# A change to a kernel

A Trainium2 kernel in raw Bass. Each change is traced through the code before it is run; then its result is given, and at the end why.

## The inputs

From the reference program:

~~~python
kernel_name = 'mk_adj_preln_d1_adj_r2_5029d9'
~~~

The reference program's inputs, by name, type and shape:

~~~text
x: float32 [2048, 256]
adj: int32 [2048, 2048]
nodemask: int32 [2048]
L0_gnn_h_target: float32 [2048, 256]
L0_gnn_ln1_scale: float32 [256]
L0_gnn_ln1_bias: float32 [256]
L0_gnn_Wq: float32 [256, 256]
L0_gnn_bq: float32 [256]
L0_gnn_Wk: float32 [256, 256]
L0_gnn_bk: float32 [256]
L0_gnn_Wv: float32 [256, 256]
L0_gnn_bv: float32 [256]
L0_gnn_Wo: float32 [256, 256]
L0_gnn_bo: float32 [256]
L0_gnn_ln2_scale: float32 [256]
L0_gnn_ln2_bias: float32 [256]
L0_gnn_W1: float32 [256, 1024]
L0_gnn_W2: float32 [1024, 256]
~~~

## The kernel

This version passes the check below. Parts that the changes do not touch are left out, as marked.

~~~python
from contextlib import ExitStack
import concourse.bass as bass
from concourse import mybir
F32 = mybir.dt.float32
F16 = mybir.dt.float16
BF16 = mybir.dt.bfloat16
I32 = mybir.dt.int32
ALU = mybir.AluOpType
ACT = mybir.ActivationFunctionType
P = 128
N = 2048
D = 256
H = 8
HD = D // H
F = 4 * D
NT = N // P
DC = D // P
FC = F // P
TB = 512
TT = TB // P
NTB = N // TB
HALF = N // 2
UNITS = NTB * H
STEPS = NT
PAIRS = 2 * TT
TILES = UNITS * STEPS
# ... lines 27 to 29 left out
RAMP = PAIRS
ROWS = 3 * HD
SHIFT_ROW = ROWS
# ... lines 33 to 37 left out
SHIFT_MAX = 65504.0
MEAN_W = 2.0 ** -11
# ... lines 40 to 66 stand in the diff
        return "qp", k + 1, QP_AT[r, s]
    if k > 0 and (r, s) in CT_AT:
        return "cT", k - 1, CT_AT[r, s]
    if k > 0 and (r, s) in WO_AT:
# ... lines 71 to 83 stand in the diff
def early_pair(e):
    return e // PAIRS, e % TT, e % PAIRS // TT
def pairs_at(u, j):
    if u == 0:
        first = RAMP + (2 * j if j < 6 else j + 6)
# ... lines 89 to 104 stand in the diff
    return i % 2, 1 + (k - 1) * TT + i // 2 + 1
def masks_dve(k, i):
    return PAIRS * k + i + 1
def gnn_kernel(nc, x, adj, nodemask, h_target, ln1_scale, ln1_bias, Wq, bq, Wk, bk, Wv, bv, Wo, bo,
               ln2_scale, ln2_bias, W1, W2, out):
    with ExitStack() as top:
# ... lines 111 to 114 left out
        def sem(name):
            return top.enter_context(nc.semaphore(name))
# ... lines 117 to 129 left out
        q_stage = sb("q_stage", [P, 2, DC, TB], F16)
# ... lines 131 to 140 left out
        shift = sb("shift", [P, TT, SHIFT_ROW + 1], F16)
# ... lines 142 to 161 left out
        LN1_G, LN1_B, BK, BQ, BO, BV, LN2_G, LN2_B, RES_B, Q_B = (cols[:, i, :] for i in range(10))
# ... lines 163 to 180 left out
        w1 = w_f32[:, 0:DC * F].rearrange("p (c n) -> p c n", c=DC)
# ... lines 182 to 184 left out
        xin = mask_nat[:, 0, :, :].rearrange("p t s -> p (t s)").bitcast(F32).rearrange("p (t d) -> p t d", d=D)
        rows2 = adj_in[:, :, :].bitcast(F32).rearrange("p b s -> p (b s)")[:, 0:2 * D].rearrange("p (k d) -> p k d", k=2)
# ... lines 187 to 192 left out
        early = [psum(f"early{i}", [P, HALF]) for i in range(2)]
        score = [psum(f"score{i}", [P, TB]) for i in range(2)]
        ctx = psum("ctx", [P, TB])
        aux = psum("aux", [P, TB])
        ctx_v = ctx[:, 0:TT * VW].rearrange("p (t w) -> p t w", w=VW)
        up = score
        row = [early[1][:, i * TB:i * TB + D] for i in range(2)]
        hp = [early[0][:, c * TB:(c + 1) * TB] for c in range(DC)]
# ... lines 201 to 206 stand in the diff
        dve_link, act_link, pool_link = sem("dve_link"), sem("act_link"), sem("pool_link")
        node_01, turned, node_ready, bc_ready, bc_done = sem("node_01"), sem("turned"), sem("node_ready"), sem("bc_ready"), sem("bc_done")
        negx_ready, z_done, var_z, std_done, rstd_done = sem("negx_ready"), sem("z_done"), sem("var_z"), sem("std_done"), sem("rstd_done")
        var_t, std_t_done, rstd_t_done = sem("var_t"), sem("std_t_done"), sem("rstd_t_done")
        xh_src, xh_tgt = sem("xh_src"), sem("xh_tgt")
        tp_ready, nT_done, nT_masked = sem("tp_ready"), sem("nT_done"), sem("nT_masked")
        kq_ready, kq_hi, kq_lo = sem("kq_ready"), sem("kq_hi"), sem("kq_lo")
        bias_mm, res_b, q_b = sem("bias_mm"), sem("res_b"), sem("q_b")
        v_ready, v_hi, v_lo = sem("v_ready"), sem("v_hi"), sem("v_lo")
        mask_dve = sem("mask_dve")
        early_ready, max_done = sem("early_ready"), sem("max_done")
        shift_ready = sem("shift_ready")
        score_ready, exp_done = sem("score_ready"), sem("exp_done")
        lo_sem = {"dve": sem("lo_dve"), "pool": sem("lo_pool")}
        ctx_done, ctx_out = sem("ctx_done"), sem("ctx_out")
        aux_ready, aux_done = sem("aux_ready"), sem("aux_done")
# ... lines 223 to 226 left out
        w_in, w_scaled, w_hi, w_lo = [sem(f"w_in{i}") for i in range(2)], sem("w_scaled"), sem("w_hi"), sem("w_lo")
        rows_in, xin_in = sem("rows_in"), sem("xin_in")
# ... lines 229 to 231 left out
        t1_done, m2_done, r_done = sem("t1_done"), sem("m2_done"), sem("r_done")
# ... lines 233 to 237 left out
        def adj_home(k, i):
# ... lines 239 to 244 stand in the diff
            return (score if i < 4 else (ctx, aux))[i % 2][:, :]
        def raw_of(k):
            return raw[:, k % 2, :].rearrange("p (t h w) -> p t h w", t=TT, h=H)
        def q_block(k):
            return qT[:, k % 2, :, :]
        def mask_ready(eng, k, h):
            eng.wait_ge(mask_dve, masks_dve(k, h * TT + TT - 1))
        def masks_free(eng, k):
# ... lines 253 to 259 stand in the diff
            @block.sync
            def _(sp):
                def rows(dram, c):
                    return dram[c * TB:(c + 1) * TB, :].rearrange("(t p) d -> p t d", p=P)
                def load_adj(k, i):
                    h, t = half_of(i)
                    slot, use = adj_use(k, i)
                    if k > 0:
                        kk, ii = (k, i - 2) if i >= 2 else (k - 1, i + PAIRS - 2)
                        sp.wait_ge(mask_dve, masks_dve(kk, ii))
                    sp.dma_start(adj_home(k, i), adj[k * TB + t * P:k * TB + (t + 1) * P, h * HALF:(h + 1) * HALF]).then_inc(
                        adj_here[slot], 16)
# ... lines 272 to 287 stand in the diff
                for i, v in enumerate((ln1_scale, ln1_bias, bk, bq, bo, bv, ln2_scale, ln2_bias)):
                    sp.dma_start(vec_r[DC * i:DC * (i + 1), :], v.rearrange("(c p) -> c p", p=P)).then_inc(vec_in, 16)
                sp.dma_start(wo[:, :, :], Wo.rearrange("(c p) n -> p c n", p=P)).then_inc(wo_in, 16)
                sp.dma_start(src[:, TT:2 * TT, :], rows(x, 1)).then_inc(x_in[1], 16)
                sp.dma_start(wq[:, :, :], Wq.rearrange("(c p) n -> p c n", p=P)).then_inc(wq_in, 16)
                sp.dma_start(src[:, 2 * TT:3 * TT, :], rows(x, 2)).then_inc(x_in[2], 16)
                sp.dma_start(wkv[:, 0, :, :], Wk.rearrange("(c p) n -> p c n", p=P)).then_inc(wk_in, 16)
                sp.dma_start(src[:, 3 * TT:4 * TT, :], rows(x, 3)).then_inc(x_in[3], 16)
                sp.dma_start(wkv[:, 1, :, :], Wv.rearrange("(c p) n -> p c n", p=P)).then_inc(wv_in, 16)
                for i in range(TT):
                    load_adj(0, i)
# ... lines 299 to 328 stand in the diff
                for i in range(4):
                    sp.wait_ge(stored[i], NT // 4 * 16)
            @block.tensor
            def _(pe):
                def mm(dst, w, m, start, stop, **more):
                    return nc.tensor.matmul(dst, w, m, start=start, stop=stop, **more)
# ... lines 335 to 347 left out
                def project(g):
# ... lines 349 to 351 left out
                        pe.wait_ge(nT_done, DC)
# ... lines 353 to 365 stand in the diff
                    if i == 0:
                        pe.wait_ge(bc_done, 2)
                        pe.wait_ge(wv_in, 16)
                    elif i in (2, 3):
                        pe.wait_ge(nT_done, DC * (len(GROUPS) - 1) + i - 1)
                    elif i in (4, 5):
                        pe.wait_ge(kq_lo, DC * (len(GROUPS) - 1) + i - 3)
                    elif i > 5:
                        pe.wait_ge(v_lo, i - 1)
                    for two in range(2):
                        n = 2 * i + two
                        for c in range(DC):
                            last = mm(bank[:, two * D:(two + 1) * D], nT[:, n // TT, c, n % TT * P:(n % TT + 1) * P],
                                      wkv[:, 1, c, :], c == 0, c == DC - 1)
                    last.then_inc(v_ready, 1)
                def early_scores(e, i):
                    u, t, half = early_pair(e)
                    k, h = divmod(u, H)
                    if i == 0:
# ... lines 385 to 391 stand in the diff
                            for c in (2 * half, 2 * half + 1):
# ... lines 393 to 400 stand in the diff
                    if i == 1:
                        last.then_inc(early_ready, 1)
                def scores(n):
                    u, m = divmod(n, STEPS)
                    k, h = divmod(u, H)
                    if m == 0:
                        pe.wait_ge(aux_done, AUX["shift", u] + 1)
# ... lines 408 to 420 left out
                    last.then_inc(score_ready, 1)
                def context(n):
                    u, m = divmod(n, STEPS)
                    if m == 0:
                        if u == 0:
# ... lines 426 to 432 stand in the diff
                            pe.wait_ge(mean_done, 2)
                        mm(ctx_v, dead_w[:, :], mean_v[:, head_of(u % H), 0:VW].unsqueeze(1).to_broadcast([P, TT, VW]), False, False,
                           skip_group_check=True)
                    v_h = v_sb[:, m, head_of(u % H), 0:VW]
                    for t in range(TT):
                        part = slice(t * P, (t + 1) * P)
                        mm(ctx_v[:, t, :], prob_hi(n % SLOTS)[:, part], v_h, m == 0 and t == 0, False, skip_group_check=True)
                        last = mm(ctx_v[:, t, :], prob_lo[:, n % SLOTS, part], v_h, False, m == STEPS - 1, skip_group_check=True)
                    last.then_inc(ctx_done, 1)
                def aux_free(job):
# ... lines 443 to 450 stand in the diff
                        last = mm(aux[0:SHIFT_ROW + 1, t * P:(t + 1) * P], shift[:, t, :], ident16[:, :], True, True)
                    last.then_inc(aux_ready, 1)
# ... lines 453 to 458 stand in the diff
                    last.then_inc(aux_ready, 1)
                def turn_context(k, c):
                    pe.wait_ge(cn_done, TT * (k + 1))
                    aux_free(("cT", k, c))
                    for t in range(TT):
                        last = nc.tensor.transpose(aux[:, t * P:(t + 1) * P], cnorm[:, t, c * P:(c + 1) * P], ident32[:, :])
                    last.then_inc(aux_ready, 1)
                def out_row(k, t):
                    if t % 2 == 0:
                        aux_free(("wo", k, t // 2))
                    dst = aux[:, t % 2 * D:(t % 2 + 1) * D]
                    for c in range(DC):
                        mm(dst, cT[:, c, t * P:(t + 1) * P], wo[:, c, :], c == 0, False, skip_group_check=True)
                    for c in range(DC):
                        last = mm(dst[:, c * P:(c + 1) * P], nTq[:, k % 2, c, t * P:(t + 1) * P], ident32[:, :], False,
                                  c == DC - 1, skip_group_check=True)
                    if t % 2 == 1:
                        last.then_inc(aux_ready, 1)
# ... lines 477 to 493 left out
                def up_bias():
                    pe.wait_ge(w_in[0], 16)
                    aux_free(("bf", 0))
                    for f in range(FC):
                        for c in range(DC):
                            last = mm(aux[:, f:f + 1], w1[:, c, f * P:(f + 1) * P], LN2_B[:, c:c + 1], c == 0, c == DC - 1)
                    last.then_inc(aux_ready, 1)
# ... lines 501 to 532 left out
                values(1)
# ... lines 534 to 548 stand in the diff
                for u in range(UNITS):
                    k, r = divmod(u, H)
                    for s in range(STEPS):
# ... lines 552 to 555 left out
                        for e in todo[:-1]:
                            if s % 2 == 0:
                                for i in range(2):
                                    early_scores(e, i)
                        for e in todo[-1:]:
# ... lines 561 to 568 stand in the diff
                            for c in range(DC):
# ... lines 570 to 577 stand in the diff
                        if k > 0:
                            if (r, s) in CT_AT:
                                turn_context(k - 1, CT_AT[r, s])
# ... lines 581 to 600 left out
                def down_products(k):
# ... lines 602 to 604 left out
                    for t in range(TT):
# ... lines 606 to 608 left out
                        part = slice(t * P, (t + 1) * P)
# ... lines 610 to 613 left out
                def turn_block(k):
                    for c in range(DC):
                        if k > 1:
                            pe.wait_ge(h_lo, DC * (k - 2) + c + 1)
                        else:
                            pe.wait_ge(max_done, UNITS * PAIRS)
                        turn_normed(k, c, hp[c]).then_inc(hp_ready, 1)
                for f in range(FC):
# ... lines 622 to 635 stand in the diff
                        up_products(k, f)
# ... lines 637 to 641 left out
            def _(act):
# ... lines 643 to 649 left out
                def rectify(c):
                    act.wait_ge(negx_ready, c + 1)
                    for t in range(TT):
                        n = c * TT + t
                        nc.scalar.activation(src[:, n, :], src[:, n, :], ACT.Relu, bias=neg_x[:, n:n + 1]).then_inc(z_done, 1)
# ... lines 655 to 658 left out
                def target_deviation(k):
                    act.wait_ge(var_t, TT * (k + 1))
                    part = slice(k * TT, (k + 1) * TT)
                    nc.scalar.activation(rstd_t[:, part], mv_t[:, part, 1], ACT.Sqrt, bias=eps_c).then_inc(std_t_done, 1)
                def features(g):
                    what = GROUPS[g]
                    for c in range(DC):
                        act.wait_ge(tp_ready, DC * g + c + 1)
                        if what == "t0":
                            dst, bias = nTq[:, 0, c, :], RES_B
                            act.wait_ge(res_b, 1)
                        else:
                            dst, bias = nT[:, what, c, :], LN1_B
                        affine(dst, score[c][:, :], LN1_G[:, c:c + 1], bias[:, c:c + 1]).then_inc(nT_done, 1)
                def high_parts(g):
                    what = GROUPS[g]
                    for m in range(DC):
                        act.wait_ge(kq_ready, DC * g + m + 1)
                        if what == "t0":
                            act.wait_ge(q_b, 1)
# ... lines 679 to 685 stand in the diff
                    nc.scalar.activation(v_sb[:, 2 * i:2 * i + 2, :, 0:HD], bank, ACT.Copy).then_inc(v_hi, 1)
                def exponential(n):
                    act.wait_ge(score_ready, n + 1)
                    if n >= SLOTS:
                        act.wait_ge(ctx_done, n - SLOTS + 1)
                    elif n == 0:
                        act.wait_ge(mask_dve, PAIRS)
# ... lines 693 to 710 left out
                def mean_out(g):
                    job_here("mean", g)
                    nc.scalar.activation(mean_f[:, g * TT:(g + 1) * TT, :],
                                         aux[:, 0:TT * 2 * HD].rearrange("p (h w) -> p h w", h=TT), ACT.Copy).then_inc(aux_done, 1)
# ... lines 715 to 717 left out
                def context_T(k, c):
                    job_here("cT", k, c)
                    nc.scalar.activation(cT[:, c, :], aux[:, :], ACT.Copy).then_inc(aux_done, 1)
                def rows_out(k, i):
                    job_here("wo", k, i)
                    nc.scalar.activation(tgt[:, k * TT + 2 * i:k * TT + 2 * i + 2, :].rearrange("p t d -> p (t d)"), aux[:, :],
                                         ACT.Copy).then_inc(aux_done, 1)
# ... lines 725 to 731 left out
                def query_features(k, c):
                    job_here("qT", k, c)
                    affine(nTq[:, k % 2, c, :], aux[:, :], LN1_G[:, c:c + 1], RES_B[:, c:c + 1]).then_inc(aux_done, 1)
                def query_high(k, m):
                    job_here("qp", k, m)
                    nc.scalar.activation(q_stage[:, 0, m, :], aux[:, :], ACT.Identity, bias=Q_B[:, m:m + 1]).then_inc(q_hi, 1)
                def bias_out():
                    job_here("bf", 0)
# ... lines 740 to 746 stand in the diff
                        w, hi, j = w2, w2_hi, i - 4
                    flat = [a.rearrange("p c n -> p (c n)")[:, j * TB:(j + 1) * TB] for a in (hi, w)]
                    nc.scalar.activation(flat[0], flat[1], ACT.Copy).then_inc(w_hi, 1)
# ... lines 750 to 755 left out
                for i in range(2):
                    act.wait_ge(bc_ready, i + 1)
                    nc.scalar.activation(node_bc[:, i * HALF:(i + 1) * HALF], early[i][:, :], ACT.Copy).then_inc(bc_done, 1)
                deviation(0)
# ... lines 760 to 773 stand in the diff
                high_values(1)
# ... lines 775 to 777 left out
                features(4)
                high_parts(3)
                high_values(2)
# ... lines 781 to 786 stand in the diff
                    exponential(n)
                for u in range(UNITS):
                    k, r = divmod(u, H)
                    for s in range(STEPS):
# ... lines 791 to 795 left out
                        job = aux_job(u, s + 2)
                        if job == ("shift", u + 1):
# ... lines 798 to 805 stand in the diff
                            if (r, s - 1) in QT_AT:
                                query_features(k + 1, QT_AT[r, s - 1])
                            if (r, s - 2) in QP_AT:
                                if QP_AT[r, s - 2] == 0:
                                    act.wait_ge(q_placed[k], PLACE)
                                query_high(k + 1, QP_AT[r, s - 2])
                        if k > 0:
                            if (r, s - 1) in CT_AT:
# ... lines 814 to 828 stand in the diff
                context_out(UNITS - 1)
                def gelus(k, f):
# ... lines 831 to 834 left out
                    nc.scalar.activation(gelu[:, f % 2, :], up[f % 2][:, :], ACT.Gelu_apprx_tanh,
                                         bias=bias_f[:, f:f + 1]).then_inc(gelu_ready, 1)
# ... lines 837 to 840 left out
                def block_high(k):
                    for c in range(DC):
                        act.wait_ge(hp_ready, DC * (k - 1) + c + 1)
                        if k > 1 and c == 0:
                            act.wait_ge(up_ready, FC * (k - 1))
# ... lines 846 to 859 stand in the diff
                for f in range(FC):
# ... lines 861 to 865 left out
            def _(dve):
# ... lines 867 to 890 left out
                def first_stats(c):
                    dve.wait_ge(x_in[c], 16)
                    part = slice(c * TT, (c + 1) * TT)
                    link(stats_of(st_x, mv_x, lambda t: src[:, c * TT + t, :], c * TT))
                    nc.vector.tensor_scalar(neg_x[:, part], mv_x[:, part, 0], -1.0, None, ALU.mult).then_inc(negx_ready, 1)
                def second_stats(c):
                    part = slice(c * TT, (c + 1) * TT)
# ... lines 898 to 901 left out
                def second_scale(c):
                    part = slice(c * TT, (c + 1) * TT)
                    dve.wait_ge(std_done, c + 1)
                    link(nc.vector.reciprocal(rstd_z[:, part], std_z[:, part]))
                    nc.vector.scalar_tensor_tensor(out=neg_z[:, part], in0=mv_z[:, part, 0], scalar=-1.0, in1=rstd_z[:, part],
                                                   op0=ALU.mult, op1=ALU.mult).then_inc(rstd_done, 1)
                def low_parts(g):
                    what = GROUPS[g]
                    for m in range(DC):
# ... lines 911 to 918 stand in the diff
                    tiles = slice(2 * i, 2 * i + 2)
                    nc.vector.tensor_tensor(v_sb[:, tiles, :, HD:2 * HD], bank, v_sb[:, tiles, :, 0:HD],
                                            ALU.subtract).then_inc(v_lo, 1)
                def make_mask(k, i):
                    slot, use = adj_use(k, i)
                    dve.wait_ge(adj_here[slot], 16 * use)
                    if k > 0 and i == 0:
                        masks_free(dve, k)
                    nc.vector.tensor_scalar(mask_half(k, i), adj_home(k, i), 0.0, BIG, ALU.is_equal, ALU.mult).then_inc(mask_dve, 1)
                def maxima(e):
                    u, t, half = early_pair(e)
                    k = u // H
                    if u % H == 0 and t == 0:
                        mask_ready(dve, k, half)
                    dve.wait_ge(early_ready, e + 1)
                    if e >= 2:
                        dve.wait_ge(max_done, e - 1)
                    dve.nop(nofuse=True)
                    nc.vector.tensor_tensor_reduce(out=early[e % 2][:, :], in0=early[e % 2][:, :],
                                                   in1=mask_nat[:, k % 2, t, half * HALF:(half + 1) * HALF], scale=1.0,
                                                   scalar=half_max[:, u % 2, 0, t:t + 1] if half else -SHIFT_MAX,
                                                   op0=ALU.subtract, op1=ALU.max,
                                                   accum_out=half_max[:, u % 2, half, t:t + 1]).then_inc(max_done, 1)
# ... lines 942 to 995 left out
                nc.vector.tensor_scalar(wq[:, :, :], wq[:, :, :], INV_SQRT_HD, None, ALU.mult).then_inc(wq_scaled, 1)
# ... lines 997 to 999 left out
                nc.vector.scalar_tensor_tensor(out=Q_B, in0=BQ, scalar=INV_SQRT_HD, in1=aux[:, 0:DC], op0=ALU.mult,
                                               op1=ALU.subtract).then_inc(q_b, 1)
                second_stats(1)
# ... lines 1003 to 1032 stand in the diff
                for u in range(UNITS):
                    k, r = divmod(u, H)
                    for j in range(PAIRS):
# ... lines 1036 to 1041 left out
                            low_part(n)
                        for e in pairs_at(u, j):
# ... lines 1044 to 1049 stand in the diff
                            if r == 0 and j == 1:
                                denominators(k - 1)
                            if (r, j) in NORM_AT:
# ... lines 1053 to 1061 stand in the diff
                    nc.vector.tensor_tensor(g_lo[:, k % 2, f, :], gelu[:, f % 2, :], g_hi[:, k % 2, f, :],
                                            ALU.subtract).then_inc(g_lo_done, 1)
# ... lines 1064 to 1109 left out
            def _(pool):
# ... lines 1111 to 1121 left out
                def source_norm(c):
                    pool.wait_ge(rstd_done, c + 1)
                    for t in range(TT):
                        n = c * TT + t
                        affine(src[:, n, :], rstd_z[:, n:n + 1], neg_z[:, n:n + 1]).then_inc(xh_src, 1)
                def target_norm(k, t):
                    if k < 3:
                        pool.wait_ge(rstd_t_done, k + 1)
                        scale, bias, i = rstd_t, neg_t, k * TT + t
                    else:
                        pool.wait_ge(rstd_l_done, 1)
                        scale, bias, i = rstd_l, neg_l, TT + t
                    affine(tgt[:, k * TT + t, :], scale[:, i:i + 1], bias[:, i:i + 1]).then_inc(xh_tgt, 1)
                def drop_sources(c):
                    for d in range(DC):
                        pool.wait_ge(nT_done, DC * (c + 1) + d + 1)
                        nc.gpsimd.tensor_tensor(nT[:, c, d, :], nT[:, c, d, :], node_bc[:, c * TB:(c + 1) * TB],
                                                ALU.mult).then_inc(nT_masked, 1)
                def context_sum(k, t):
# ... lines 1141 to 1149 stand in the diff
                                 for a in ((w1_lo, w1, w1_hi) if i < 4 else (w2_lo, w2, w2_hi)))
                    nc.gpsimd.tensor_tensor(lo, w, hi, ALU.subtract).then_inc(w_lo, 1)
# ... lines 1152 to 1162 left out
                for t in range(TT):
                    target_norm(0, t)
# ... lines 1165 to 1174 stand in the diff
                nc.gpsimd.memset(mean_v[:, :, 2 * HD:VS], 1.0).then_inc(mean_done, 1)
# ... lines 1176 to 1182 stand in the diff
                            nc.gpsimd.tensor_tensor(mean_t, mean_f[:, :, 0:HD], mean_f[:, :, HD:2 * HD], ALU.add).then_inc(mean_sum, 1)
                        if u == 0 and m == 12:
# ... lines 1185 to 1187 left out
                        if k > 0 and (r, m) in SUM_AT:
# ... lines 1189 to 1198 stand in the diff
                for k in range(NTB):
                    if k == 0:
                        pool.wait_ge(aux_ready, AUX["hT", 0, 1] + 1)
# ... lines 1202 to 1214 left out
def kernel(**inputs):
# ... lines 1216 to 1221 left out
    for name in _INS:
        a = np.ascontiguousarray(inputs[name])
        arrays[f"in_{name}"] = a
        args.append(nc.dram_tensor(f"in_{name}", a.shape, mb.dt.from_np(a.dtype), kind="ExternalInput").ap())
# ... lines 1226 to 1229 left out
~~~

## The check

Each version is built for the chip and then run in the instruction-level simulator with its race detector on. The run must end, and the outputs must be finite and agree with the reference within bounds. A version can fail by a data race, a semaphore race, a deadlock, NaN or inf, wrong values, a read of memory that it has not written, or a refusal by the build. The simulator fills memory that was never written with NaN and refuses most reads of bytes that still belong to an earlier tile.

## Change 1, to the kernel above

~~~diff
--- before.py
+++ after.py
@@ -40,27 +40,29 @@
 DEAD_W = 2.0 ** -67
 PLACE = 12 * 16
 FIRST = 3 * 16
+REST = PLACE - FIRST
 GROUPS = ("t0", 0, 1, 2, 3)
 SHIFT_STEP = 8
-MEAN_AT = {(0, 1): 0, (0, 4): 1}
 CT_AT = {(2, 1): 0, (2, 4): 1}
 WO_AT = {(2, 11): 0, (3, 1): 1}
 QT_AT = {(3, 5): 0, (3, 11): 1}
 QP_AT = {(4, 1): 0, (4, 11): 1}
-HT_AT = {(7, 1): 0, (7, 4): 1}
-BF_AT = {(0, 4): 0}
-MASK_DVE = [(0, 6), (1, 2), (1, 7), (2, 4), (3, 1), (4, 1), (4, 5), (5, 2)]
-SUM_AT = [(0, 5), (0, 11), (1, 3), (1, 9)]
-NORM_AT = [(0, 4), (0, 7), (1, 3), (1, 6)]
-DVE_LO = (2, 6, 10, 14)
+HT_AT = {(5, 1): 0, (5, 4): 1}
+MASK_DVE = [(0, 6), (2, 1), (2, 4), (2, 7), (3, 7), (4, 3), (4, 7), (5, 3)]
+LOAD_AT = [0, 0, 0, 2, 2, 3, 4, 4]
+SUM_AT = [(0, 3), (0, 11), (1, 1), (1, 7)]
+NORM_AT = [(0, 5), (1, 1), (1, 3), (1, 5)]
+SCALE_AT = [2, 3, 4, 5]
+HIGH_AT = [3, 4, 5, 6, 7, 12, 13, 14]
+LOW_AT = [4, 5, 6, 7, 13, 14, 15, 21]
+BIAS_AT = STEPS + 2
+DVE_LO = [(2, 6, 10, 14)] * (UNITS - 2) + [tuple(range(1, STEPS, 2))] * 2
 def head_of(r):
     return r % 2 * TT + r // 2
 def aux_job(u, s):
     k, r = divmod(u, H)
     if s == SHIFT_STEP + (u == 0):
         return ("shift", u + 1) if u + 1 < UNITS else None
-    if k == 0 and (r, s) in MEAN_AT:
-        return "mean", MEAN_AT[r, s]
     if k + 1 < NTB and (r, s) in QT_AT:
         return "qT", k + 1, QT_AT[r, s]
     if k + 1 < NTB and (r, s) in QP_AT:
@@ -71,13 +73,13 @@
         return "wo", k - 1, WO_AT[r, s]
     if k == NTB - 1 and (r, s) in HT_AT:
         return "hT", 0, HT_AT[r, s]
-    if k == NTB - 1 and (r, s) in BF_AT:
+    if u * STEPS + s == BIAS_AT:
         return "bf", 0
     return None
 def lead_width(k):
     return 2 * TT if k == 0 else TT
 def aux_numbers():
-    jobs = [("shift", 0)] + [aux_job(u, s) for u in range(UNITS) for s in range(STEPS) if aux_job(u, s)]
+    jobs = [("mean", 0), ("mean", 1), ("shift", 0)] + [aux_job(u, s) for u in range(UNITS) for s in range(STEPS) if aux_job(u, s)]
     jobs += [("cT", NTB - 1, c) for c in range(DC)] + [("wo", NTB - 1, i) for i in range(TT // 2)]
     return {job: i for i, job in enumerate(jobs)}
 AUX = aux_numbers()
@@ -89,16 +91,18 @@
         return range(first, first + (2 if j < 6 else 1))
     first = u * PAIRS + LEAD + j
     return range(first, min(first + 1, UNITS * PAIRS))
-def lo_done(n):
-    u, m = divmod(n, STEPS)
-    mine = len(DVE_LO)
-    if m in DVE_LO:
-        return "dve", u * mine + DVE_LO.index(m) + 1
-    return "pool", u * (STEPS - mine) + m - sum(x < m for x in DVE_LO) + 1
+def lo_counts():
+    count, done = {"dve": 0, "pool": 0}, []
+    for n in range(TILES):
+        who = "dve" if n % STEPS in DVE_LO[n // STEPS] else "pool"
+        count[who] += 1
+        done.append((who, count[who]))
+    return done
+LO_DONE = lo_counts()
 def lo_here(u, j):
-    first = [m for m in DVE_LO if m < 3] if u == 0 and j == 0 else []
-    soon = [u * STEPS + m for m in range(2 * j + 3, 2 * j + 5) if m % STEPS in DVE_LO]
-    return first + [n for n in soon if n < TILES]
+    first = [n for n in range(3)] if u == 0 and j == 0 else []
+    soon = range(u * STEPS + 2 * j + 3, u * STEPS + 2 * j + 5)
+    return [n for n in [*first, *soon] if n < TILES and LO_DONE[n][0] == "dve"]
 def adj_use(k, i):
     if k == 0:
         return i, 1
@@ -201,6 +205,7 @@
         x_in, tgt_in = [sem(f"x_in{i}") for i in range(NTB)], [sem(f"tgt_in{i}") for i in range(NTB)]
         vec_in, node_in, cols_ready, wk_in, wv_in, wq_in, wo_in = sem("vec_in"), sem("node_in"), sem("cols_ready"), sem("wk_in"), sem("wv_in"), sem("wq_in"), sem("wo_in")
         adj_here = [sem(f"adj_here{i}") for i in range(PAIRS)]
+        q_first = sem("q_first")
         k_first, k_placed, q_placed = [sem(f"k_first{i}") for i in range(NTB)], [sem(f"k_placed{i}") for i in range(NTB)], [sem(f"q_placed{i}") for i in range(NTB)]
         ones_placed = sem("ones_placed")
         made, zeroed, wq_scaled = sem("made"), sem("zeroed"), sem("wq_scaled")
@@ -239,6 +244,8 @@
             return adj0[i] if k == 0 else adj_in[:, i % 2, :]
         def prob_hi(slot):
             return prob[:, slot, :].bitcast(BF16).rearrange("p (t two) -> p t two", two=2)[:, :, 1]
+        def proj_bank(g, m):
+            return early[0][:, m * TB:(m + 1) * TB] if g == 1 else (ctx, aux)[m][:, :]
         def value_bank(i):
             if i < 2:
                 return early[1][:, i * TB:(i + 1) * TB]
@@ -253,7 +260,7 @@
             if k == 1:
                 for c in range(NTB):
                     eng.wait_ge(k_first[c], FIRST)
-                    eng.wait_ge(k_placed[c], PLACE - FIRST)
+                    eng.wait_ge(k_placed[c], REST)
             else:
                 eng.wait_ge(score_ready, (k - 1) * H * STEPS)
         with nc.Block() as block:
@@ -272,16 +279,17 @@
                 def place(dst, stage, g, part, r, done):
                     sp.dma_start(dst[r * HD:(r + 1) * HD, 2 * g:2 * g + 2, :].rearrange("p h t -> p (h t)"),
                                  stage[g * HD:(g + 1) * HD, part, :, :].rearrange("p m t -> p (m t)")).then_inc(done, 16)
-                def place_q(k):
-                    for g in range(TT):
+                def place_q(k, groups):
+                    for g in groups:
                         for r, part in enumerate((0, 1, 0)):
-                            place(q_block(k), q_stage, g, part, r, q_placed[k])
-                def place_k(c):
-                    sp.wait_ge(kq_hi, DC * (c + 2))
-                    sp.wait_ge(kq_lo, DC * (c + 2))
-                    for g in range(TT):
+                            place(q_block(k), q_stage, g, part, r, q_first if k == 0 and g == 0 else q_placed[k])
+                def place_k(c, groups):
+                    for g in groups:
                         for r, part in enumerate((0, 0, 1)):
                             place(kT[:, c, :, :], k_stage[:, c], g, part, r, k_placed[c] if g else k_first[c])
+                def staged(g):
+                    sp.wait_ge(kq_hi, DC * (g + 1))
+                    sp.wait_ge(kq_lo, DC * (g + 1))
                 sp.dma_start(src[:, 0:TT, :], rows(x, 0)).then_inc(x_in[0], 16)
                 sp.dma_start(tgt[:, 0:TT, :], rows(h_target, 0)).then_inc(tgt_in[0], 16)
                 sp.dma_start(node_i[:, :], nodemask.rearrange("(t p) -> t p", p=P)).then_inc(node_in, 16)
@@ -299,30 +307,43 @@
                 sp.wait_ge(made, 1)
                 sp.dma_start(kT[SHIFT_ROW:SHIFT_ROW + 1, :, :, :].rearrange("o c h t -> o (c h t)"), ones16[:, :]).then_inc(
                     ones_placed, 16)
-                sp.wait_ge(kq_hi, DC)
-                sp.wait_ge(kq_lo, DC)
-                place_q(0)
                 for c in (1, 2):
                     sp.dma_start(tgt[:, c * TT:(c + 1) * TT, :], rows(h_target, c)).then_inc(tgt_in[c], 16)
-                place_k(0)
+                staged(0)
+                place_q(0, range(1))
+                staged(1)
+                place_k(0, range(1))
                 for i in range(TT, PAIRS):
                     load_adj(0, i)
+                place_q(0, range(1, TT))
+                staged(2)
+                place_k(1, range(1))
+                place_k(0, range(1, TT))
+                staged(3)
+                place_k(2, range(1))
+                staged(4)
+                place_k(3, range(1))
                 for c in range(1, NTB):
-                    place_k(c)
+                    place_k(c, range(1, TT))
                 sp.dma_start(tgt[:, 3 * TT:4 * TT, :], rows(h_target, 3)).then_inc(tgt_in[3], 16)
                 sp.wait_ge(v_ready, NT // 2)
                 for i, (dst, w) in enumerate(((w1, W1), (w2, W2))):
                     sp.dma_start(dst, w.rearrange("(c p) n -> p c n", p=P)).then_inc(w_in[i], 16)
-                for k in range(1, NTB):
-                    for i in range(PAIRS):
-                        load_adj(k, i)
-                    sp.wait_ge(aux_done, AUX["qp", k, 1] + 1)
-                    place_q(k)
-                sp.wait_ge(mask_dve, masks_dve(NTB - 1, PAIRS - 1))
-                for i, v in enumerate((ln2_scale, ln2_bias)):
-                    sp.dma_start(rows2[:, i, :], v.partition_broadcast(P)).then_inc(rows_in, 16)
-                sp.wait_ge(score_ready, (NTB - 1) * H * STEPS)
-                sp.dma_start(xin, x.rearrange("(t p) d -> p t d", p=P)).then_inc(xin_in, 16)
+                for u in range(UNITS):
+                    k, r = divmod(u, H)
+                    if k + 1 < NTB:
+                        for i in range(PAIRS):
+                            if LOAD_AT[i] == r:
+                                load_adj(k + 1, i)
+                        if r == 4:
+                            sp.wait_ge(aux_done, AUX["qp", k + 1, 1] + 1)
+                            place_q(k + 1, range(TT))
+                    elif r == 0:
+                        sp.wait_ge(mask_dve, masks_dve(NTB - 1, PAIRS - 1))
+                        for i, v in enumerate((ln2_scale, ln2_bias)):
+                            sp.dma_start(rows2[:, i, :], v.partition_broadcast(P)).then_inc(rows_in, 16)
+                        sp.wait_ge(score_ready, (NTB - 1) * H * STEPS)
+                        sp.dma_start(xin, x.rearrange("(t p) d -> p t d", p=P)).then_inc(xin_in, 16)
                 for n in range(NT):
                     sp.wait_ge(y_done, n + 1)
                     sp.dma_start(out[n * P:(n + 1) * P, :], yout[:, n % 4, :]).then_inc(stored[n % 4], 16)
@@ -353,13 +374,15 @@
                     else:
                         pe.wait_ge(wk_in, 16)
                         pe.wait_ge(nT_masked, DC * (what + 1))
+                    if g == 1:
+                        pe.wait_ge(bc_done, 1)
                     for m in range(DC):
-                        if g > 0:
-                            pe.wait_ge(kq_lo, DC * (g - 1) + m + 1)
+                        if g > 1:
+                            pe.wait_ge(kq_lo, DC * (0 if g == 2 else g - 1) + m + 1)
                         for c in range(DC):
                             w = wq[:, c, m * P:(m + 1) * P] if what == "t0" else wkv[:, 0, c, m * P:(m + 1) * P]
                             r = nTq[:, 0, c, :] if what == "t0" else nT[:, what, c, :]
-                            last = mm((ctx, aux)[m][:, :], w, r, c == 0, c == DC - 1)
+                            last = mm(proj_bank(g, m), w, r, c == 0, c == DC - 1)
                         last.then_inc(kq_ready, 1)
                 def values(i):
                     bank = value_bank(i)
@@ -385,7 +408,7 @@
                         if e >= 2:
                             pe.wait_ge(max_done, e - 1)
                         if e == 0:
-                            pe.wait_ge(bc_done, 1)
+                            pe.wait_ge(kq_lo, 2 * DC)
                         if e == 1:
                             pe.wait_ge(v_lo, 2)
                         if u in (0, 2) and t == 0:
@@ -393,8 +416,12 @@
                                 if u == 0:
                                     pe.wait_ge(k_first[c], FIRST)
                                 else:
-                                    pe.wait_ge(k_placed[c], PLACE - FIRST)
-                        if e % (H * PAIRS) == 0:
+                                    pe.wait_ge(k_placed[c], REST)
+                        if e == 0:
+                            pe.wait_ge(q_first, FIRST)
+                        elif e == 2 * PAIRS:
+                            pe.wait_ge(q_placed[0], REST)
+                        elif e % (H * PAIRS) == 0:
                             pe.wait_ge(q_placed[k], PLACE)
                     last = mm(early[e % 2][:, i * TB:(i + 1) * TB], q_block(k)[0:ROWS, h, t * P:(t + 1) * P],
                               kT[0:ROWS, 2 * half + i, h, :], True, True)
@@ -426,7 +453,7 @@
                             pe.wait_ge(v_lo, NT // 2)
                         else:
                             pe.wait_ge(ctx_out, u)
-                    who, count = lo_done(n)
+                    who, count = LO_DONE[n]
                     pe.wait_ge(lo_sem[who], count)
                     if m == STEPS - 1:
                         if u == 0:
@@ -443,8 +470,6 @@
                     if AUX[job] > 0:
                         pe.wait_ge(aux_done, AUX[job])
                 def shift_row(u):
-                    if u == 0:
-                        pe.wait_ge(v_lo, NT // 2)
                     pe.wait_ge(shift_ready, u + 1)
                     aux_free(("shift", u))
                     for t in range(TT):
@@ -453,6 +478,7 @@
                 def sum_values(g):
                     aux_free(("mean", g))
                     pe.wait_ge(zeroed, 3)
+                    pe.wait_ge(v_lo, NT // 2)
                     for n in range(NT):
                         last = mm(aux[:, 0:TT * 2 * HD].rearrange("p (h w) -> p h w", h=TT), mean_w[:, :],
                                   v_sb[:, n, g * TT:(g + 1) * TT, 0:2 * HD], n == 0, n == NT - 1)
@@ -534,15 +560,20 @@
                 turn_rows(4)
                 project(3)
                 values(2)
+                for i in range(2):
+                    early_scores(0, i)
                 project(4)
-                for e in range(TT):
+                for e in range(1, TT):
                     for i in range(2):
                         early_scores(e, i)
-                    values(e + 3)
+                    values(e + 2)
+                values(6)
                 values(7)
                 for e in range(TT, RAMP):
                     for i in range(2):
                         early_scores(e, i)
+                    if e >= RAMP - 2:
+                        sum_values(e - RAMP + 2)
                 shift_row(0)
                 for n in range(AHEAD):
                     scores(n)
@@ -561,8 +592,8 @@
                             early_scores(e, s % 2)
                         if aux_job(u, s) == ("shift", u + 1):
                             shift_row(u + 1)
-                        if k == 0 and (r, s) in MEAN_AT:
-                            sum_values(MEAN_AT[r, s])
+                        if n == BIAS_AT:
+                            up_bias()
                         if k + 1 < NTB:
                             if (r, s) in QT_AT:
                                 turn_targets(k + 1, QT_AT[r, s])
@@ -570,8 +601,6 @@
                                 if (r, s - c) in QP_AT:
                                     queries(k + 1, QP_AT[r, s - c], c)
                         else:
-                            if (r, s) in BF_AT:
-                                up_bias()
                             if (r, s) in HT_AT:
                                 aux_free(("hT", 0, HT_AT[r, s]))
                                 turn_normed(0, HT_AT[r, s], aux).then_inc(aux_ready, 1)
@@ -622,14 +651,15 @@
                     up_products(0, f)
                     if f == 3:
                         turn_block(1)
-                for c in range(DC):
-                    turn_context(NTB - 1, c)
+                    if f in (5, 6):
+                        turn_context(NTB - 1, f - 5)
                 for f in range(FC):
                     up_products(1, f)
-                    if f == 3:
+                    if f in (1, 3):
+                        for t in (f - 1, f):
+                            out_row(NTB - 1, t)
+                    if f == 5:
                         turn_block(2)
-                for t in range(TT):
-                    out_row(NTB - 1, t)
                 down_products(0)
                 for k in range(2, NTB):
                     for f in range(FC):
@@ -679,7 +709,7 @@
                             dst, bias = q_stage[:, 0, m, :], Q_B
                         else:
                             dst, bias = k_stage[:, what, 0, m, :], BK
-                        nc.scalar.activation(dst, (ctx, aux)[m][:, :], ACT.Identity, bias=bias[:, m:m + 1]).then_inc(kq_hi, 1)
+                        nc.scalar.activation(dst, proj_bank(g, m), ACT.Identity, bias=bias[:, m:m + 1]).then_inc(kq_hi, 1)
                 def high_values(i):
                     act.wait_ge(v_ready, i + 1)
                     bank = value_bank(i).rearrange("p (t h d) -> p t h d", t=2, h=H)
@@ -740,7 +770,7 @@
                     nc.scalar.activation(bias_f[:, :], aux[:, 0:FC], ACT.Copy).then_inc(aux_done, 1)
                 def weight_high(i):
                     if i < 4:
-                        act.wait_ge(w_scaled, i // 2 + 1)
+                        act.wait_ge(w_scaled, i + 1)
                         w, hi, j = w1, w1_hi, i
                     else:
                         act.wait_ge(w_in[1], 16)
@@ -760,14 +790,14 @@
                 features(0)
                 rectify(1)
                 features(1)
+                rectify(2)
                 deviation(1)
-                rectify(2)
                 high_parts(0)
                 rectify(3)
                 deviation(2)
                 high_parts(1)
+                features(2)
                 deviation(3)
-                features(2)
                 high_values(0)
                 features(3)
                 high_parts(2)
@@ -781,6 +811,10 @@
                 high_parts(4)
                 for i in range(3, NT // 2):
                     high_values(i)
+                act.wait_ge(q_first, FIRST)
+                act.wait_ge(q_placed[0], REST)
+                for g in range(2):
+                    mean_out(g)
                 negated(0)
                 row_out(0)
                 for n in range(AHEAD):
@@ -798,8 +832,10 @@
                             negated(u + 1)
                         if aux_job(u, s - 1) == ("shift", u + 1):
                             row_out(u + 1)
-                        if k == 0 and (r, s - 1) in MEAN_AT:
-                            mean_out(MEAN_AT[r, s - 1])
+                        if n - 1 == BIAS_AT:
+                            bias_out()
+                        if s == 6 and u in HIGH_AT:
+                            weight_high(HIGH_AT.index(u))
                         if u == 0 and s == 10:
                             mean_high()
                         if k + 1 < NTB:
@@ -814,15 +850,11 @@
                                 context_T(k - 1, CT_AT[r, s - 1])
                             if (r, s - 2) in WO_AT:
                                 rows_out(k - 1, WO_AT[r, s - 2])
-                            if r == 5 and s == 15:
+                            if r == 4 and s == 1:
                                 row_deviation(k - 1, lead_width(k - 1))
-                            if r == 6 and s in (2, 4, 7, 11):
+                            if r == 5 and s in (2, 4, 7, 11):
                                 second_norm(k - 1, (2, 4, 7, 11).index(s))
                         if k == NTB - 1:
-                            if (r, s - 1) in BF_AT:
-                                bias_out()
-                            if r in (2, 3, 4, 5) and s in (6, 14):
-                                weight_high(2 * (r - 2) + (s == 14))
                             if (r, s - 1) in HT_AT:
                                 job_here("hT", 0, HT_AT[r, s - 1])
                                 normed_high(0, HT_AT[r, s - 1], aux[:, :])
@@ -846,14 +878,14 @@
                         normed_high(k, c, hp[c])
                 for f in range(FC):
                     gelus(0, f)
+                    if f in (5, 6):
+                        context_T(NTB - 1, f - 5)
                 block_high(1)
-                for c in range(DC):
-                    context_T(NTB - 1, c)
                 for f in range(FC):
                     gelus(1, f)
+                    if f in (2, 4):
+                        rows_out(NTB - 1, f // 2 - 1)
                 block_high(2)
-                for i in range(TT // 2):
-                    rows_out(NTB - 1, i)
                 row_deviation(NTB - 1, lead_width(NTB - 1))
                 for t in range(TT):
                     second_norm(NTB - 1, t)
@@ -911,8 +943,12 @@
                         dve.wait_ge(kq_hi, DC * g + m + 1)
                         bias = Q_B if what == "t0" else BK
                         hi, lo = ((q_stage[:, i, m, :] if what == "t0" else k_stage[:, what, i, m, :]) for i in range(2))
-                        nc.vector.scalar_tensor_tensor(out=lo, in0=(ctx, aux)[m][:, :], scalar=bias[:, m:m + 1], in1=hi,
+                        nc.vector.scalar_tensor_tensor(out=lo, in0=proj_bank(g, m), scalar=bias[:, m:m + 1], in1=hi,
                                                        op0=ALU.add, op1=ALU.subtract).then_inc(kq_lo, 1)
+                def scale_weight(i):
+                    dve.wait_ge(aux_ready, AUX["bf", 0] + 1)
+                    part = w1[:, i // 2, i % 2 * TB:(i % 2 + 1) * TB]
+                    nc.vector.tensor_scalar(part, part, LN2_G[:, i // 2:i // 2 + 1], None, ALU.mult).then_inc(w_scaled, 1)
                 def low_values(i):
                     dve.wait_ge(v_hi, i + 1)
                     bank = value_bank(i).rearrange("p (t h d) -> p t h d", t=2, h=H)
@@ -1003,30 +1039,28 @@
                 second_scale(1)
                 first_stats(3)
                 second_stats(2)
-                low_parts(0)
                 second_scale(2)
                 second_stats(3)
+                low_parts(0)
                 low_parts(1)
                 second_scale(3)
-                for i in range(2):
-                    make_mask(0, i)
                 low_values(0)
-                for i in range(2, TT):
-                    make_mask(0, i)
                 for k in range(1, 3):
                     target_stats(k)
                 low_parts(2)
                 low_values(1)
-                make_mask(0, 4)
+                for i in range(TT):
+                    make_mask(0, i)
                 low_parts(3)
                 low_values(2)
-                make_mask(0, 5)
+                maxima(0)
+                make_mask(0, 4)
                 low_parts(4)
-                for e in range(TT):
+                for e in range(1, TT):
                     maxima(e)
-                    low_values(e + 3)
-                    if e < 2:
-                        make_mask(0, e + 6)
+                    low_values(e + 2)
+                    make_mask(0, e + 4)
+                low_values(6)
                 low_values(7)
                 for e in range(TT, RAMP):
                     maxima(e)
@@ -1044,6 +1078,8 @@
                             maxima(e)
                         if u == 0 and j in (4, 5):
                             target_norm(j - 3)
+                        if j == 6 and u in SCALE_AT:
+                            scale_weight(SCALE_AT.index(u))
                         if k + 1 < NTB and (r, j) in MASK_DVE:
                             make_mask(k + 1, MASK_DVE.index((r, j)))
                         if k > 0:
@@ -1053,9 +1089,9 @@
                                 context_norm(k - 1, NORM_AT.index((r, j)))
                             if r == 2 and j < TT and k == 1:
                                 next_stats(NTB - 1, j)
-                            if r == 5 and 3 <= j < 3 + TT:
+                            if r == 3 and 3 <= j < 3 + TT:
                                 lead_stats(k - 1, j - 3, j == 2 + TT)
-                            if r == 6 and j == 1:
+                            if r == 4 and j == 2:
                                 lead_scale(k - 1, lead_width(k - 1))
                 def gelu_low(k, f):
                     dve.wait_ge(g_hi_done, FC * k + f + 1)
@@ -1141,9 +1177,6 @@
                     pool.wait_ge(ctx_out, (k + 1) * H)
                     r = raw_of(k)[:, t, :, :]
                     nc.gpsimd.tensor_tensor(r[:, :, 0:HD], r[:, :, 0:HD], r[:, :, HD:2 * HD], ALU.add).then_inc(csum_done, 1)
-                def scale_weight(c):
-                    pool.wait_ge(aux_ready, AUX["bf", 0] + 1)
-                    nc.gpsimd.tensor_scalar(w1[:, c, :], w1[:, c, :], LN2_G[:, c:c + 1], None, ALU.mult).then_inc(w_scaled, 1)
                 def weight_low(i):
                     pool.wait_ge(w_hi, i + 1)
                     lo, w, hi = (a.rearrange("p c n -> p (c n)")[:, i % 4 * TB:(i % 4 + 1) * TB]
@@ -1165,10 +1198,12 @@
                 source_norm(0)
                 pool.wait_ge(bc_done, 2)
                 drop_sources(0)
-                for c in range(1, NTB):
-                    source_norm(c)
-                for c in range(1, NTB):
-                    drop_sources(c)
+                source_norm(1)
+                source_norm(2)
+                drop_sources(1)
+                source_norm(3)
+                drop_sources(2)
+                drop_sources(3)
                 nc.gpsimd.memset(v_sb[:, :, :, 2 * HD:VS], 1.0).then_inc(zeroed, 1)
                 nc.gpsimd.memset(shift[:, :, :], 0.0).then_inc(zeroed, 1)
                 nc.gpsimd.memset(mean_w[:, :], MEAN_W).then_inc(zeroed, 1)
@@ -1176,7 +1211,7 @@
                 for u in range(UNITS):
                     k, r = divmod(u, H)
                     for m in range(STEPS):
-                        if m not in DVE_LO:
+                        if m not in DVE_LO[u]:
                             low_part(u * STEPS + m)
                         if u == 0 and m == 6:
                             pool.wait_ge(aux_done, AUX["mean", 1] + 1)
@@ -1189,10 +1224,8 @@
                             context_sum(k - 1, SUM_AT.index((r, m)))
                         if k + 1 < NTB and r == 2 and m in (0, 1, 3, 4):
                             target_norm(k + 1, (0, 1, 3, 4).index(m))
-                        if k == NTB - 1 and r == 1 and m in (3, 10):
-                            scale_weight((3, 10).index(m))
-                        if k == NTB - 1 and r in (3, 4, 5, 6) and m in (4, 12):
-                            weight_low(2 * (r - 3) + (m == 12))
+                        if m == 12 and u in LOW_AT:
+                            weight_low(LOW_AT.index(u))
                 for t in range(TT):
                     context_sum(NTB - 1, t)
                 pool.wait_ge(rows_in, 32)
~~~

### Trace

1. Hunks in order.
 - Constants: `REST` = 192-48 = 144, job tables moved, `MEAN_AT` gone, `BIAS_AT` = 18, per-unit `DVE_LO`.
 - `aux_job`/`aux_numbers`: "mean" jobs lead the list, "bf" moves to (1,2).
 - `lo_counts` replaces `lo_done`.
 - New semaphore `q_first`; new `proj_bank` (g = 1 uses `early[0]`); `masks_free` uses `REST`.
 - SP: `place_q` and `place_k` take groups, `staged` holds the waits, and the load order changes.
 - PE: `project`, `early_scores`, `context`, `shift_row`, `sum_values`, prologue, loop and tail change.
 - ACT: `high_parts`, `weight_high`, prologue, loop and tail change.
 - DVE: `low_parts`, a new `scale_weight`, prologue and loop.
 - Pool: `scale_weight` goes; normalisation order and `weight_low` slots change.

2. AUX numbering. The list now begins mean 0, mean 1, shift 0, then (0,9) shift 1, (1,2) bf, (1,8) shift 2. PE issues `sum_values(0)` at e = 6, `sum_values(1)` at e = 7, then `shift_row(0)`, and `up_bias()` on `n == BIAS_AT`. ACT drains in the same order: `mean_out(0)`, `mean_out(1)`, `row_out(0)`, then `bias_out()` one tile after 18. At u = 1, s = 2 no other table claims the slot, since `QT_AT` holds (3,5) and (3,11) and the CT and WO entries need k > 0. The numbering matches the issue order.

3. `sum_values(0)` has job index 0, so `aux_free` adds no wait. Could it overwrite the `aux` bank while values(7) is still read there? The added `pe.wait_ge(v_lo, NT // 2)` needs all eight `low_values`, the last reader of that bank. The same wait covers `v_sb`, and the wait removed from `shift_row` now stands before it on the same PE queue. DVE issues `low_values(7)` before `maxima(4)`, so PE at e = 6 finds it reachable.

4. Projection banks. For g = 1 the output goes to `early[0]`, which held the node broadcast; ACT copies it out and `pe.wait_ge(bc_done, 1)` precedes the matmul. For g = 2 the wait is `DC * 0 + m + 1` on `kq_lo`, so group 0 has left ctx/aux. For g = 3 it is 5 + m, which is group 2 drained. `early_scores(0)` reuses `early[0]` after `pe.wait_ge(kq_lo, 2 * DC)` = 4, which is both parts of group 1. ACT's read of each part precedes DVE's through `kq_hi`. This place is ordered.

5. Prologue cycle? PE issues `early_scores(0)` before `project(4)`. It needs `k_first[0]`, `k_first[1]` at 48 and `q_first` at 48. SP reaches `place_k(1, range(1))` after `staged(2)`, needing `kq_lo` 6, from `low_parts(2)`; PE has issued `project(2)` and `project(3)` earlier. The `load_adj(0, i)` calls in between have no wait for k = 0. e = 4 has half 1 and needs `k_first[2]` and `k_first[3]`, whose `staged(4)` depends on `project(4)`, already issued by then. DVE's `maxima(0)` needs masks 0 to 3, issued before it. The printed order leads to no cycle here.

6. Counts on the place semaphores. `k_first[c]` gets 3 DMAs = 48, and `k_placed[c]` gets groups 1 to 3, 9 DMAs = 144 = `REST`, as before. For q the destination semaphore is `q_first if k == 0 and g == 0 else q_placed[k]`. So for k = 0, `place_q(0, range(1))` puts 48 on `q_first`, and `place_q(0, range(1, TT))` puts 9 × 16 = 144 on `q_placed[0]`. For k = 0, 1, 2, `place_q(k + 1, range(TT))` puts 12 × 16 = 192 on `q_placed[k + 1]`.

7. Who waits on `q_placed[0]`? PE at e = 16 waits `REST`, which 144 meets. The ACT prologue waits `REST` too. PE at e % 64 == 0 for e > 0 waits `PLACE` with k of 1 or more, which 192 meets. One more waiter is untouched by any hunk, in the ACT main loop:
 `if QP_AT[r, s - 2] == 0:` / `act.wait_ge(q_placed[k], PLACE)` / `query_high(k + 1, ...)`.
 `QP_AT` still has (4,1): 0. With k = 0, r = 4, s = 3 (u = 4), this waits `q_placed[0]` >= 192.

8. Can anything lift `q_placed[0]` from 144 to 192? The only increments of it come through `place(..., done)` from `place_q` with k = 0; SP's later loop calls `place_q(k + 1, ...)`, so index 1 upwards. Before the change a single `place_q(0)` issued 12 DMAs and reached 192 exactly. The hunk `@@ -798,8 +832,10 @@` ends at line 805 and the next starts at 814, so the wait stands as printed with `PLACE = 12 * 16`. The Trainium skill states that a DMA raises its semaphore by 16 in full, so nine DMAs give 144 and no more.

9. What follows. ACT is one in-order queue and stops at u = 4, s = 3. `query_high(1, 0)` never raises `q_hi`. The exponentials after it never issue, so the context matmuls lack new probabilities, PE stalls, and `aux_done` never reaches `AUX["qp", 1, 1] + 1`, on which SP waits before `place_q(1, ...)`. No engine can release ACT. This hang does not depend on timing.

10. Remaining places, with attention to anything met before u = 4. `scale_weight(i)` on DVE runs at u = 2..5, j = 6, after `aux_ready` passes the bf job, so `up_bias` has read the unscaled `w1`. Pieces `w1[:, i // 2, i % 2 * TB:...]` equal flat slice i of `weight_high`, which waits `w_scaled` i + 1 at u = 3..6. `weight_low` at u = 4..7 waits `w_hi`. The homes of `w1_hi` and `w1_lo`, and so any aliasing with data live at u = 3, are in left-out lines.

11. `LO_DONE`: for units 0 to 29 DVE takes (2, 6, 10, 14); for units 30 and 31 the odd m. `lo_here(0, 0)` starts with tile 2, then tiles 3 and 4 filtered by owner. Pool uses `m not in DVE_LO[u]`, the same split, so both counts agree. Pool's `drop_sources(1)` now waits `nT_done` 6 after `source_norm(2)`; ACT's `features(2)` needs only PE's turned rows, so the chain closes forward.

12. Weighing: the prologue rearrangement, aux order and weight slots show no ordering fault in the printed lines. The split of block 0's query placement leaves ACT waiting for 192 on a semaphore that ends at 144. That is certain on every schedule, so the forecast is a stop in the first block at unit 4.

Verdict before the run: it deadlocks (chance of passing: 3 in 100).

### Result

The version deadlocked.

~~~text
DeadlockException: Deadlock detected!
simulate(): machine quiescent with 53 timeline(s) still parked — deadlock:
  core 0 I-10482: parked on SemWait { wait: SyncWait { sync_type: semaphore, id: 132, ant_name: Some("q_placed0"), wait_mode: sem_ge_imm, wait_value: Some(192), wait_reg: None }, receive_overhead_ns: 4 }
  core 0 I-12753: parked on SemWait { wait: SyncWait { sync_type: semaphore, id: 192, ant_name: Some("q_hi"), wait_mode: sem_ge_imm, wait_value: Some(1), wait_reg: None }, receive_overhead_ns: 7 }
  core 0 I-14372: parked on SemWait { wait: SyncWait { sync_type: semaphore, id: 175, ant_name: Some("exp_done"), wait_mode: sem_ge_imm, wait_value: Some(74), wait_reg: None }, receive_overhead_ns: 35 }
[cut]
~~~

## Trying a fix

Steps 7 to 9 found this fault: the park on "q_placed0" at 192 is the ACT wait before `query_high(1, 0)`, where nine DMAs supply 144. The park on "q_hi" at 1 follows from it. A repair must make block 0's wait `REST`. The message is cut.

~~~diff
--- before.py
+++ after.py
@@ -844,5 +844,5 @@
                             if (r, s - 2) in QP_AT:
                                 if QP_AT[r, s - 2] == 0:
-                                    act.wait_ge(q_placed[k], PLACE)
+                                    act.wait_ge(q_placed[k], PLACE if k > 0 else REST)
                                 query_high(k + 1, QP_AT[r, s - 2])
                         if k > 0:
~~~

For k = 0 the wait becomes 144, which the nine DMAs reach, and the prologue of ACT has already waited for the other three on `q_first`, so all twelve reads of `q_stage` precede its overwrite. Blocks 1 and 2 keep 192. The risk is a fault that the stop hid after unit 4: the moved weight pieces, whose homes are left out, or the rearranged tail, whose printed order of jobs agrees between PE and ACT. A pass is more likely than not. Chance of passing: 77 in 100.

The patched version passed the check.

The run confirms that the stop at unit 4 is gone and that nothing behind it fails the check; the patched version was not run on a chip. The patch cures the fault and gives up nothing. "A repair must make block 0's wait `REST`" is too strong: the ACT prologue already has `act.wait_ge(q_placed[0], REST)`, so the later wait could also be left out for block 0.

## Why change 1 failed

The rule comes from the code: a `wait_ge` needs increments of its own semaphore that add up to its value. In the starting kernel one `place_q(0)` put all twelve DMAs on the semaphore that ACT waits for, so its full value arrived.

A chip would hang too (not run): by the Trainium skill's DMA page each DMA's full increment is the 16 asked for, so 144 is final.

The trace in hindsight. The forecast was right, and steps 6 to 8, which decided it, hold. Step 10 left the homes of `w1_hi` and `w1_lo` open because those lines are not printed. The deadlock did not settle that doubt, but the patched version keeps the same weight slots and met no fault in the simulator. No run showed a second fault.

To carry over. When a change splits the DMAs that raise one semaphore between two, list every wait on the old semaphore, including those in lines the diff does not touch, and compare each value with the new total for each index.
